# A change to a kernel

A Trainium2 kernel in Tile for eight cores. Each change is traced through the code before it is run; then its result is given, and at the end why.

## The inputs

From the reference program:

~~~python
kernel_name = 'mk_adaln_d1_jaxref_r8_046fdc'
~~~

The reference program's inputs, by name, type and shape, before any split over the cores:

~~~text
L0_attn_hidden_states: bfloat16 [2, 512, 512]
L0_attn_w_qa: bfloat16 [512, 192]
L0_attn_g_qa: bfloat16 [192]
L0_attn_w_qb: bfloat16 [192, 6144]
L0_attn_w_kva: bfloat16 [512, 128]
L0_attn_g_kva: bfloat16 [64]
L0_attn_w_kvb: bfloat16 [64, 8192]
L0_attn_w_o: bfloat16 [4096, 512]
L0_ffn_lora_A: bfloat16 [8, 16, 512]
L0_ffn_lora_B: bfloat16 [8, 512, 16]
L0_ffn_W: bfloat16 [512, 512]
L0_ffn_bias: bfloat16 [512]
L0_ffn_lora_weights: bfloat16 [8]
L0_c: bfloat16 [2, 512]
L0_wmod: bfloat16 [512, 3072]
~~~

## The kernel

This version passes the check below.

~~~python
import numpy as np
import ml_dtypes
import concourse.bass as bass
import concourse.tile as tile
from concourse import mybir
from concourse.libnrt import (
    TRN2_NUM_CORES_PER_NODE,
    PhysicalAddress,
    get_dma_mask_from_physical,
    logical_to_physical_core_id,
)
BF = mybir.dt.bfloat16
F32 = mybir.dt.float32
AF = mybir.ActivationFunctionType
ALU = mybir.AluOpType
NODE = TRN2_NUM_CORES_PER_NODE
QK = 192
LN_EPS = 1e-5
RMS_EPS = 1e-6
def input_shard_spec():
    heads = ("core_b", "hbm")
    return {
        "L0_attn_hidden_states": ("core_a", heads, None),
        "L0_attn_w_qb": (None, heads),
        "L0_attn_w_kvb": (None, heads),
        "L0_attn_w_o": (heads, None),
        "L0_c": ("core_a", None),
    }
def _rope_tables():
    inv = 1.0 / 10000.0 ** (np.arange(0, 64, 2, dtype=np.float32) / 64.0)
    freqs = np.outer(np.arange(512, dtype=np.float32), inv).astype(np.float32)
    emb = np.concatenate([freqs, freqs], -1)
    cos = np.cos(emb)
    sin = np.sin(emb)
    sin[:, :32] *= -1.0
    return cos, sin
def _q_tables():
    cos, sin = _rope_tables()
    c2 = np.concatenate([cos.T, cos.T], 0)
    s2 = np.concatenate([sin.T, sin.T], 0)
    return np.concatenate([c2, s2], 1).astype(ml_dtypes.bfloat16)
def _k_tables():
    cos, sin = _rope_tables()
    return np.concatenate([cos, sin], 1).astype(np.float32)
def _bits(mask):
    return [e for e in range(16) if mask >> e & 1]
def _spread(src, dsts, per):
    taken, out = 0, []
    for d in dsts:
        mine = [e for e in _bits(get_dma_mask_from_physical(src, d)) if not taken >> e & 1][:per]
        assert len(mine) == per
        m = sum(1 << e for e in mine)
        taken |= m
        out.append(m)
    return out
def _chip(arm):
    base = arm.logical - arm.logical % 8
    phys = [logical_to_physical_core_id(lg % NODE, arm.node_id_4 & 1, trn_type="TRN2")
            for lg in range(base, base + 8)]
    return arm.logical % 8, phys
def _send(arm, phys, to, mask, src, dst, sem):
    return bass.RemoteDMATransfer(
        dma_engine_mask=mask, srcs=[src],
        dsts=[bass.Dst(dst, rid=arm.pa.rid, pnc=PhysicalAddress.from_phys(phys[to]).pnc, write_sem=sem)],
        alu_op=bass.HOSTGEN_ALU_COPY)
def kernel(tc, ins, outs):
    from contextlib import ExitStack
    with ExitStack() as st:
        _kernel(st, tc, ins, outs)
def _kernel(st, tc, ins, outs):
    nc = tc.nc
    ET = mybir.EngineType
    x_d = ins["L0_attn_hidden_states"]
    c_d = ins["L0_c"]
    wmod_d = ins["L0_wmod"]
    wqa_d = ins["L0_attn_w_qa"]
    wkva_d = ins["L0_attn_w_kva"]
    gqa_d = ins["L0_attn_g_qa"]
    gkva_d = ins["L0_attn_g_kva"]
    wqb_d = ins["L0_attn_w_qb"]
    wkvb_d = ins["L0_attn_w_kvb"]
    wo_d = ins["L0_attn_w_o"]
    la_d = ins["L0_ffn_lora_A"]
    lb_d = ins["L0_ffn_lora_B"]
    fw_d = ins["L0_ffn_W"]
    fb_d = ins["L0_ffn_bias"]
    lw_d = ins["L0_ffn_lora_weights"]
    out_d = outs[0]
    qt_const = nc.inline_tensor(_q_tables(), name="qtab")
    kt_const = nc.inline_tensor(_k_tables(), name="ktab")
    sb = st.enter_context(tc.sbuf_pool(name="sb", bufs=1))
    psS = st.enter_context(tc.psum_pool(name="psS", bufs=2))
    psA = st.enter_context(tc.psum_pool(name="psA", bufs=2))
    psO = st.enter_context(tc.psum_pool(name="psO", bufs=2))
    def T(shape, dt, name):
        return sb.tile(shape, dt, name=name)
    def PS(dt=F32):
        return psS.tile([128, 1024 if dt == F32 else 2048], dt, name="ps_s", tag="s")
    def PA(dt=F32):
        return psA.tile([128, 512 if dt == F32 else 1024], dt, name="ps_a", tag="a")
    def PO(dt=F32):
        return psO.tile([128, 512 if dt == F32 else 1024], dt, name="ps_o", tag="o")
    x = T([128, 512], BF, "x")
    cT = T([128, 4], BF, "cT")
    wmC = T([128, 4, 512], BF, "wmC")
    wmS = T([128, 4, 512], BF, "wmS")
    wmG = T([128, 4, 512], BF, "wmG")
    wmB = T([128, 4, 1536], BF, "wmB")
    wqa = T([128, 4, 192], BF, "wqa")
    wkva = T([128, 4, 128], BF, "wkva")
    wqb = T([96, 2, 8, 192], BF, "wqb")
    wkvb = T([128, 4, 256], BF, "wkvb")
    wo = T([128, 8, 512], BF, "wo")
    qtab = T([128, 2, 512], BF, "qtab")
    ktab = T([128, 128], F32, "ktab")
    gq_b = T([128, 192], BF, "gq_b")
    gk_b = T([128, 64], BF, "gk_b")
    lA = T([128, 512], BF, "lA")
    lB = [T([128, 8, 16], BF, "lB%d" % i) for i in range(4)]
    fW = T([128, 4, 512], BF, "fW")
    coef = T([128, 1], BF, "coef")
    fb = T([1, 512], BF, "fb")
    snd = T([128, 584], BF, "snd")
    kv = T([128, 4, 584], BF, "kv")
    recv = [T([128, 4, 256], BF, "recv%d" % i) for i in range(2)]
    fin = [T([128, 8, 256], BF, "fin%d" % i) for i in range(2)]
    part = [T([128, 4, 2, 128], BF, "part%d" % i) for i in range(2)]
    res = [T([128, 256], BF, "res%d" % i) for i in range(2)]
    cc = st.enter_context(tc.collective(
        replica_groups=[list(range(8))],
        shared_outs=[kv[:], recv[0][:], recv[1][:], fin[0][:], fin[1][:]], sems=5))
    st.enter_context(tc.manual_schedule(engines={ET.PE, ET.Activation, ET.DVE, ET.Pool, ET.SP}))
    nc.scalar.preload_act_table_set("natural_log_exp_and_others")
    nc.scalar.dma_start(out=cT[:], in_=c_d[0, :].rearrange("(p j) -> p j", p=128))
    wm_v = wmod_d[:, :].rearrange("(p j) f -> p j f", p=128)
    nc.sync.dma_start(out=x[:], in_=x_d[0, :, :])
    nc.sync.dma_start(out=wmS[:], in_=wm_v[:, :, 0:512])
    nc.sync.dma_start(out=wmC[:], in_=wm_v[:, :, 512:1024])
    nc.sync.dma_start(out=wqa[:], in_=wqa_d[:, :].rearrange("(p j) f -> p j f", p=128))
    nc.sync.dma_start(out=wkva[:], in_=wkva_d[:, :].rearrange("(p j) f -> p j f", p=128))
    nc.sync.dma_start(out=wqb[:], in_=wqb_d[:, :].rearrange("(k p) (h c) -> p k h c", p=96, h=8))
    for e in range(2):
        nc.sync.dma_start(out=wkvb[64 * e:64 * e + 64, :, :],
                          in_=wkvb_d[:, :].rearrange("l (r e c) -> e l r c", r=4, e=2)[e])
    nc.sync.dma_start(out=qtab[:], in_=qt_const[:, :].rearrange("p (a t) -> p a t", a=2))
    ident_t = T([128, 128], BF, "ident")
    ident = ident_t[:]
    ones = T([128, 128], BF, "ones")
    nc.vector.memset(ones[:], 1.0)
    nc.gpsimd.affine_select(out=ident, in_=ones[:], pattern=[[-1, 128]], base=0, channel_multiplier=1,
                            compare_op=ALU.is_equal, fill=0.0)
    pid = nc.gpsimd.partition_id()
    nc.gpsimd.dma_start(out=ktab[:], in_=kt_const[bass.ds((pid % 4) * 128, 128), :])
    nc.gpsimd.dma_start(out=gq_b[:], in_=gqa_d[:].partition_broadcast(128))
    nc.gpsimd.dma_start(out=gk_b[:], in_=gkva_d[:].partition_broadcast(128))
    nc.gpsimd.dma_start(out=coef[:], in_=lw_d[:].unsqueeze(1).to_broadcast([8, 16]))
    eps = T([128, 2], F32, "eps")
    nc.vector.memset(eps[:, 0:1], LN_EPS)
    nc.vector.memset(eps[:, 1:2], 1e-18)
    nc.vector.memset(snd[:], 1.0)
    meanm = T([128, 128], BF, "meanm")
    nc.vector.memset(meanm[:], 1.0 / 512)
    sig = T([128, 4], F32, "sig")
    siluT = T([128, 4], BF, "siluT")
    nc.scalar.activation(sig[:], cT[:], AF.Exp, scale=-1.0)
    nc.vector.tensor_scalar(sig[:], sig[:], 1.0, None, ALU.add)
    nc.vector.reciprocal(sig[:], sig[:])
    nc.vector.tensor_tensor(siluT[:], cT[:], sig[:], ALU.mult)
    def h4(ap):
        return ap.rearrange("p (h q) -> p q h", q=4)
    def modcols(ps, n, w):
        for kc in range(4):
            for j in range(4):
                nc.tensor.matmul(ps[:, n + kc:n + kc + 1], lhsT=w(j, kc), rhs=siluT[:, j:j + 1],
                                 start=(j == 0), stop=(j == 3))
    def lnstats(src, tag):
        s6 = T([128, 6], F32, "s6" + tag)
        mv = T([128, 2], F32, "mv" + tag)
        rs = T([128, 1], F32, "rs" + tag)
        nc.vector.bn_stats(s6[:], src)
        nc.vector.bn_aggr(mv[:], s6[:])
        nc.scalar.activation(rs[:], mv[:, 1:2], AF.Ln, bias=eps[:, 0:1])
        nc.scalar.activation(rs[:], rs[:], AF.Exp, scale=-0.5)
        return mv, rs
    mv, rs = lnstats(x[:], "1")
    xn = T([128, 512], BF, "xn")
    xnT = T([128, 4, 128], BF, "xnT")
    hT = T([128, 4, 128], BF, "hT")
    nc.vector.tensor_scalar(xn[:], x[:], mv[:, 0:1], rs[:, 0:1], ALU.subtract, ALU.mult)
    xps = PO(BF)
    for j in range(4):
        nc.tensor.transpose(xps[:, j * 128:(j + 1) * 128], h4(xn[:])[:, j, :], ident)
    nc.scalar.copy(xnT[:], xps[:, 0:512].rearrange("p (j t) -> p j t", j=4))
    ms = PO()
    modcols(ms, 0, lambda j, kc: h4(wmS[:, j, :])[:, kc, :])
    sa = T([128, 4], F32, "sa")
    ca1 = T([128, 4], F32, "ca1")
    nc.vector.tensor_copy(sa[:], ms[:, 0:4])
    mc = PA()
    modcols(mc, 0, lambda j, kc: h4(wmC[:, j, :])[:, kc, :])
    nc.vector.tensor_scalar(ca1[:], mc[:, 0:4], 1.0, None, ALU.add)
    for j in range(4):
        nc.vector.tensor_scalar(hT[:, j, :], xnT[:, j, :], ca1[:, j:j + 1], sa[:, j:j + 1], ALU.mult, ALU.add)
    z = PS()
    for j in range(4):
        nc.tensor.matmul(z[:, 0:192], lhsT=hT[:, j, :], rhs=wqa[:, j, :], start=(j == 0), stop=(j == 3))
    for j in range(4):
        nc.tensor.matmul(z[:, 192:256], lhsT=hT[:, j, :], rhs=wkva[:, j, 0:64], start=(j == 0), stop=(j == 3))
    z2 = PA()
    for j in range(4):
        nc.tensor.matmul(z2[:, 0:64], lhsT=hT[:, j, :], rhs=wkva[:, j, 64:128], start=(j == 0), stop=(j == 3))
    zq, zk, zr = z[:, 0:192], z[:, 192:256], z2[:, 0:64]
    ssq = T([128, 2], F32, "ssq")
    junk = T([128, 256], BF, "junk")
    rinv = T([128, 2], F32, "rinv")
    kin = T([128, 192], BF, "kin")
    qc = T([128, 192], BF, "qc")
    kr1 = T([128, 64], F32, "kr1")
    kr2 = T([128, 64], F32, "kr2")
    nc.scalar.activation(junk[:, 0:192], zq, AF.Square, scale=192.0 ** -0.5, accum_out=ssq[:, 0:1])
    nc.scalar.activation(junk[:, 192:256], zk, AF.Square, scale=64.0 ** -0.5, accum_out=ssq[:, 1:2])
    nc.vector.tensor_tensor(kr1[:], zr, ktab[:, 0:64], ALU.mult)
    nc.vector.tensor_tensor(kr2[:, 0:32], zr[:, 32:64], ktab[:, 64:96], ALU.mult)
    nc.vector.tensor_tensor(kr2[:, 32:64], zr[:, 0:32], ktab[:, 96:128], ALU.mult)
    nc.vector.tensor_tensor(kin[:, 64:128], kr1[:], kr2[:], ALU.add)
    nc.scalar.activation(rinv[:], ssq[:], AF.Ln, bias=eps[:, 1:2])
    nc.scalar.activation(rinv[:], rinv[:], AF.Exp, scale=0.5)
    nc.vector.tensor_scalar(rinv[:], rinv[:], RMS_EPS, None, ALU.add)
    nc.vector.reciprocal(rinv[:], rinv[:])
    nc.vector.scalar_tensor_tensor(
        kin[:].rearrange("p (a c) -> p a c", a=3)[:, 0:3:2, :], zk.unsqueeze(1).to_broadcast([128, 2, 64]),
        rinv[:, 1:2], gk_b[:].unsqueeze(1).to_broadcast([128, 2, 64]), ALU.mult, ALU.mult)
    nc.vector.scalar_tensor_tensor(qc[:], zq, rinv[:, 0:1], gq_b[:], ALU.mult, ALU.mult)
    wqT = T([128, 8, 2, 96], BF, "wqT")
    wkT = T([128, 8, 64], BF, "wkT")
    wvT = T([128, 8, 64], BF, "wvT")
    WA = T([96, 2, 8, 64], BF, "WA")
    WR = T([96, 2, 8, 64], BF, "WR")
    WB = T([96, 2, 8, 64], BF, "WB")
    for k in range(2):
        nc.gpsimd.tensor_copy(WR[:, k, :, :], wqb[:, k, :, 128:192])
        nc.gpsimd.tensor_copy(WB[:, k, :, 0:32], wqb[:, k, :, 160:192])
        nc.gpsimd.tensor_copy(WB[:, k, :, 32:64], wqb[:, k, :, 128:160])
    nc.gpsimd.tensor_copy(snd[:, 512:576], kin[:, 0:64])
    def wq_half(half):
        ps = PS(BF)
        pv = ps[:, 0:768].rearrange("p (h k c) -> p h k c", h=4, k=2)
        for h in range(4):
            for k in range(2):
                nc.tensor.transpose(pv[:, h, k, :], wqb[:, k, 4 * half + h, 0:128], ident[0:96, 0:96])
        return pv
    pv0 = wq_half(0)
    tk = PO(BF)
    for e in range(2):
        nc.tensor.transpose(tk[:, e * 128:e * 128 + 128], kin[:, 64 - 64 * e:192 - 64 * e], ident)
    tq = PO(BF)
    for k in range(2):
        nc.tensor.transpose(tq[0:96, k * 128:(k + 1) * 128], qc[:, k * 96:(k + 1) * 96], ident)
    nc.scalar.copy(snd[:, 256:512], tk[:, 0:256])
    nc.vector.tensor_copy(snd[0:96, 0:256], tq[0:96, 0:256])
    for arm in tc.SwitchCoreId([ET.Pool], n=4 * NODE):
        rank, phys = _chip(arm)
        b0 = rank - rank % 4
        masks = _spread(phys[rank], phys[b0:b0 + 4], 4)
        cc.remote_dma_fused([_send(arm, phys, b0 + j, masks[j], snd[:], kv[:, rank % 4, :], cc.sems[0].sem)
                             for j in range(4)])
    cc.wait_inc(cc.sems[0], 16, acquire=[kv[:]])
    nc.gpsimd.memset(wo[0:1, 0, 0:2], 0.0)
    nc.sync.dma_start(out=wo[:], in_=wo_d[:, :].rearrange("(h p) f -> p h f", p=128))
    nc.sync.dma_start(out=wmG[:], in_=wm_v[:, :, 1024:1536])
    nc.sync.dma_start(out=wmB[:], in_=wm_v[:, :, 1536:3072])
    nc.sync.dma_start(out=fb[:], in_=fb_d[:].unsqueeze(0))
    nc.sync.dma_start(out=fW[:], in_=fw_d[:, :].rearrange("(c p) f -> p c f", p=128))
    for oc in range(4):
        nc.sync.dma_start(out=lB[oc][:], in_=lb_d[:, oc * 128:(oc + 1) * 128, :].rearrange("n p r -> p n r"))
    nc.sync.dma_start(out=lA[:], in_=la_d[:, :, :].rearrange("n r f -> (n r) f"))
    nc.vector.tensor_copy(wqT[:, 0:4, :, :], pv0)
    pv1 = wq_half(1)
    ps = PO(BF)
    for r in range(4):
        nc.tensor.transpose(ps[:, r * 128:(r + 1) * 128], wkvb[:, r, 0:128], ident)
    nc.scalar.copy(wqT[:, 4:8, :, :], pv1)
    nc.vector.tensor_copy(wkT[:], ps[:, 0:512].rearrange("p (h l) -> p h l", h=8))
    mps = PS()
    for k in range(2):
        for h in range(8):
            nc.tensor.matmul(mps[0:96, k * 512 + (h ^ 1) * 64:k * 512 + (h ^ 1) * 64 + 64],
                             lhsT=wqT[:, h, k, :], rhs=wkT[:, h, :], start=True, stop=True)
    for k, cp in ((0, nc.vector.tensor_copy), (1, nc.scalar.copy)):
        cp(WA[:, k, :, :], mps[0:96, k * 512:(k + 1) * 512].rearrange("p (h c) -> p h c", h=8))
    ps = PO(BF)
    for r in range(4):
        nc.tensor.transpose(ps[:, r * 128:(r + 1) * 128], wkvb[:, r, 128:256], ident)
    nc.vector.tensor_copy(wvT[:], ps[:, 0:512].rearrange("p (h l) -> p h l", h=8))
    Q = T([128, 8, 512], BF, "Q")
    O = T([128, 4, 8, 64], BF, "O")
    OT = T([128, 4, 512], BF, "OT")
    L = T([128, 8, 4], F32, "L")
    Wvo = T([128, 4, 512], BF, "Wvo")
    ga = T([128, 4], F32, "ga")
    Ps = {}
    def qcT(k):
        return kv[0:96, :, k * 128:(k + 1) * 128]
    def KT(h, kt):
        return kv[:, kt, 256 + 128 * (h % 2):384 + 128 * (h % 2)]
    def qproj(r):
        t1 = sb.tile([128, 512], BF, name="t1", tag="t1", bufs=2)
        t2 = sb.tile([128, 512], BF, name="t2", tag="t2", bufs=2)
        a, rr, b = PA(), PA(), PO()
        for dst, w in ((rr, WR), (b, WB), (a, WA)):
            for k in range(2):
                nc.tensor.matmul(dst[:], lhsT=w[:, k, 2 * r:2 * r + 2, :].rearrange("p h c -> p (h c)"), rhs=qcT(k),
                                 start=(k == 0), stop=(k == 1))
        nc.vector.tensor_tensor(t1[:], rr[:], qtab[:, 0, :], ALU.mult)
        nc.vector.tensor_tensor(t2[:], b[:], qtab[:, 1, :], ALU.mult)
        nc.scalar.copy(Q[64:128, 2 * r, :], a[64:128, :])
        nc.scalar.copy(Q[0:64, 2 * r + 1, :], a[0:64, :])
        nc.vector.tensor_tensor(Q[0:64, 2 * r, :], t1[0:64, :], t2[0:64, :], ALU.add)
        nc.vector.tensor_tensor(Q[64:128, 2 * r + 1, :], t1[64:128, :], t2[64:128, :], ALU.add)
    def S(h):
        P = sb.tile([128, 4, 512], BF, name="P", tag="P", bufs=3)
        Ps[h] = P
        for half in range(2):
            s = PS()
            for i in range(2):
                kt = 2 * half + i
                nc.tensor.matmul(s[:, i * 512:(i + 1) * 512], lhsT=KT(h, kt), rhs=Q[:, h, :],
                                 start=True, stop=True)
            nc.scalar.activation(P[:, 2 * half:2 * half + 2, :], s[:].rearrange("p (k t) -> p k t", k=2),
                                 AF.Exp, scale=QK ** -0.5)
    def PV(h):
        P = Ps.pop(h)
        o = PO()
        ov = o[:, 0:260].rearrange("p (q f) -> p q f", q=4)
        for qt in range(4):
            for kt in range(4):
                nc.tensor.matmul(ov[:, qt, :], lhsT=P[:, kt, qt * 128:(qt + 1) * 128],
                                 rhs=kv[:, kt, 512:577], start=(kt == 0), stop=(kt == 3))
        nc.vector.reciprocal(L[:, h, :], ov[:, :, 64])
        nc.vector.tensor_tensor(O[:, :, h, :], ov[:, :, 0:64],
                                L[:, h, :].unsqueeze(2).to_broadcast([128, 4, 64]), ALU.mult)
    def otrans(r):
        ps = PO(BF)
        for qt in range(4):
            nc.tensor.transpose(ps[:, qt * 128:(qt + 1) * 128],
                                O[:, qt, 2 * r:2 * r + 2, :].rearrange("p e l -> p (e l)"), ident)
        nc.vector.tensor_copy(OT[:, r, :], ps[:, 0:512])
    def wvo(r):
        ps = PO()
        for e in range(2):
            nc.tensor.matmul(ps[64 * e:64 * e + 64, :], lhsT=wvT[:, 2 * r + e, :], rhs=wo[:, 2 * r + e, :],
                             start=True, stop=True)
        nc.vector.tensor_copy(Wvo[:, r, :], ps[:])
    def gatecol(src, dst, tag):
        sg = T([128, 4], F32, "sg" + tag)
        mg = T([128, 4], F32, "mg" + tag)
        nc.vector.tensor_scalar(sg[:], src, 0.0, 0.5, ALU.is_ge, ALU.subtract)
        nc.scalar.activation(mg[:], src, AF.Abs, scale=2.0)
        nc.vector.scalar_tensor_tensor(dst, mg[:], 0.5, sg[:], ALU.max, ALU.mult)
    def acc(ps, hc, rs):
        for r in rs:
            nc.tensor.matmul(ps[:, 0:512], lhsT=h4(Wvo[:, r, :])[:, hc, :], rhs=OT[:, r, :],
                             start=(r == 0), stop=(r == 3))
    def evac(ps, hc):
        dst = part[hc // 2][:, :, hc % 2, :]
        src = ps[:, 0:512].rearrange("p (j t) -> p j t", j=4)
        if hc % 2 == 0:
            nc.scalar.mul(dst, src, ga[:, hc:hc + 1])
        else:
            nc.vector.tensor_scalar(dst, src, ga[:, hc:hc + 1], None, ALU.mult)
    mods = T([128, 12], F32, "mods")
    cb1 = T([128, 4], F32, "cb1")
    gb = T([128, 4], F32, "gb")
    fbc = T([128, 4], F32, "fbc")
    sbrep = T([128, 4, 128], BF, "sbrep")
    fbrep = T([128, 4, 128], BF, "fbrep")
    dg = T([128, 4, 128], BF, "dg")
    BT = T([128, 512], BF, "BT")
    W2u = T([128, 4, 512], BF, "W2u")
    W2c = T([128, 4, 512], BF, "W2c")
    W2 = T([128, 4, 512], BF, "W2")
    coef2 = T([128, 1], F32, "coef2")
    def mod_ga():
        g = PO()
        modcols(g, 0, lambda j, kc: h4(wmG[:, j, :])[:, kc, :])
        gatecol(g[:, 0:4], ga[:], "a")
    def mod_b():
        m = PO()
        modcols(m, 0, lambda j, kc: h4(wmB[:, j, 0:512])[:, kc, :])
        modcols(m, 4, lambda j, kc: h4(wmB[:, j, 512:1024])[:, kc, :])
        modcols(m, 8, lambda j, kc: wmB[:, j, 1024 + kc * 128:1152 + kc * 128])
        for oc in range(4):
            nc.tensor.matmul(m[:, 12 + oc:13 + oc], lhsT=fb[0:1, oc * 128:(oc + 1) * 128], rhs=ones[0:1, 0:1],
                             start=True, stop=True)
        nc.vector.tensor_copy(mods[:], m[:, 0:12])
        nc.vector.tensor_copy(fbc[:], m[:, 12:16])
        nc.vector.tensor_scalar(cb1[:], mods[:, 4:8], 1.0, None, ALU.add)
        gatecol(mods[:, 8:12], gb[:], "b")
        nc.vector.tensor_scalar(coef2[:], coef[:], 2.0, None, ALU.mult)
        for oc in range(4):
            nc.gpsimd.tensor_scalar(dg[:, oc, :], ident, gb[:, oc:oc + 1], None, ALU.mult)
        nc.gpsimd.tensor_copy(sbrep[:], mods[:, 0:4].unsqueeze(2).to_broadcast([128, 4, 128]))
        nc.gpsimd.tensor_copy(fbrep[:], fbc[:].unsqueeze(2).to_broadcast([128, 4, 128]))
    def w_bt():
        ps = PO()
        for oc in range(4):
            nc.tensor.matmul(ps[:, oc * 128:(oc + 1) * 128], lhsT=lB[oc][:].rearrange("p n r -> p (n r)"),
                             rhs=dg[:, oc, :], start=True, stop=True)
        nc.vector.tensor_scalar(BT[:], ps[:], coef2[:, 0:1], None, ALU.mult)
    def w_eff(kc):
        ps = PO()
        nc.tensor.matmul(ps[:], lhsT=h4(lA[:])[:, kc, :], rhs=BT[:], start=True, stop=False)
        for oc in range(4):
            nc.tensor.matmul(ps[:, oc * 128:(oc + 1) * 128], lhsT=h4(fW[:, oc, :])[:, kc, :],
                             rhs=dg[:, oc, :], start=False, stop=(oc == 3))
        nc.vector.tensor_copy(W2u[:, kc, :], ps[:])
        nc.gpsimd.tensor_scalar(W2c[:, kc, :], W2u[:, kc, :], cb1[:, kc:kc + 1], None, ALU.mult)
    def w_center():
        ps = PO()
        for kc in range(4):
            nc.tensor.matmul(ps[:], lhsT=meanm[:], rhs=W2c[:, kc, :], start=(kc == 0), stop=(kc == 3))
        for kc in range(4):
            nc.vector.tensor_tensor(W2[:, kc, :], W2c[:, kc, :], ps[:], ALU.subtract)
    qproj(0)
    qproj(1)
    S(0)
    S(1)
    PV(0)
    qproj(2)
    S(2)
    PV(1)
    otrans(0)
    wvo(0)
    S(3)
    PV(2)
    qproj(3)
    S(4)
    PV(3)
    otrans(1)
    wvo(1)
    mod_ga()
    S(5)
    PV(4)
    wvo(2)
    mod_b()
    S(6)
    PV(5)
    otrans(2)
    wvo(3)
    w_bt()
    w_eff(0)
    S(7)
    w_eff(1)
    PV(6)
    a01 = [PA(), PA()]
    for hc in range(2):
        acc(a01[hc], hc, range(3))
    PV(7)
    LO, HI = 1e-30, 1e30
    lc = T([128, 32], F32, "lc")
    bad = T([128, 32], BF, "bad")
    flag = T([1, 1], mybir.dt.int32, "flag")
    Lf = L[:].rearrange("p h q -> p (h q)")
    nc.vector.tensor_scalar(lc[:], Lf, LO, HI, ALU.max, ALU.min)
    nc.vector.tensor_tensor(bad[:], lc[:], Lf, ALU.not_equal)
    a23 = [PS(), PS()]
    for hc in range(2):
        acc(a23[hc], 2 + hc, range(3))
    otrans(3)
    bps = PO()
    nc.tensor.matmul(bps[0:1, 0:32], lhsT=ones[:, 0:1], rhs=bad[:], start=True, stop=True)
    nc.vector.tensor_reduce(flag[:], bps[0:1, 0:32], mybir.AxisListType.X, ALU.max)
    for hc in range(4):
        p = (a01 + a23)[hc]
        acc(p, hc, [3])
        evac(p, hc)
    redo = nc.values_load(flag[0:1, 0:1], engines=[ET.PE, ET.Activation, ET.DVE, ET.Pool, ET.SP],
                          min_val=0, max_val=128)
    Pf = T([128, 512], BF, "Pf")
    PfT = T([128, 4, 128], BF, "PfT")
    nmx = T([128, 1], F32, "nmx")
    li = T([128, 1], F32, "li")
    with tc.If(redo != 0, preferred_fallthrough_block=False):
        with tc.For_i(0, 4, 1, hint_engines=()) as r:
            with tc.For_i(0, 4, 1, hint_engines=()) as qt:
                for e in range(2):
                    s = PS()
                    off = 256 + 128 * e
                    nc.tensor.matmul(s[:, 0:512],
                                     lhsT=Q[:].rearrange("p h t -> p (h t)")[:, bass.ds(r * 1024 + qt * 128 + e * 512, 128)],
                                     rhs=kv[:, :, off:off + 128], start=True, stop=True)
                    nc.vector.tensor_reduce(nmx[:], s[:, 0:512], mybir.AxisListType.X, ALU.max)
                    nc.vector.tensor_scalar(nmx[:], nmx[:], -QK ** -0.5, None, ALU.mult)
                    nc.scalar.activation(Pf[:], s[:, 0:512], AF.Exp, scale=QK ** -0.5, bias=nmx[:, 0:1])
                    tp = PO(BF)
                    for kt in range(4):
                        nc.tensor.transpose(tp[:, kt * 128:(kt + 1) * 128], Pf[:, kt * 128:(kt + 1) * 128], ident)
                    nc.vector.tensor_copy(PfT[:], tp[:, 0:512].rearrange("p (k q) -> p k q", k=4))
                    o = PO()
                    for kt in range(4):
                        nc.tensor.matmul(o[:, 0:65], lhsT=PfT[:, kt, :], rhs=kv[:, kt, 512:577],
                                         start=(kt == 0), stop=(kt == 3))
                    nc.vector.reciprocal(li[:], o[:, 64:65])
                    nc.vector.tensor_scalar(
                        O[:].rearrange("p q h l -> p (q h l)")[:, bass.ds(qt * 512 + r * 128 + e * 64, 64)],
                        o[:, 0:64], li[:, 0:1], None, ALU.mult)
        for r in range(4):
            otrans(r)
        for hc in range(4):
            p = PS()
            acc(p, hc, range(4))
            evac(p, hc)
    for half in range(2):
        for arm in tc.SwitchCoreId([ET.Pool], n=4 * NODE):
            rank, phys = _chip(arm)
            b0 = rank - rank % 4
            masks = _spread(phys[rank], phys[b0:b0 + 4], 4)
            cc.remote_dma_fused([_send(arm, phys, b0 + j, masks[j], part[half][:, j, :, :],
                                       recv[half][:, rank % 4, :], cc.sems[1 + half].sem)
                                 for j in range(4)])
    w_eff(2)
    w_eff(3)
    w_center()
    x2v = PO()
    for kc in range(4):
        nc.tensor.matmul(x2v[:], lhsT=sbrep[:, kc, :], rhs=W2u[:, kc, :], start=(kc == 0), stop=False)
    for oc in range(4):
        nc.tensor.matmul(x2v[:, oc * 128:(oc + 1) * 128], lhsT=fbrep[:, oc, :], rhs=dg[:, oc, :],
                         start=False, stop=False)
    x2T = [T([128, 2, 128], BF, "x2T%d" % i) for i in range(2)]
    x2 = T([128, 512], F32, "x2")
    for half in range(2):
        xs = PA()
        for j in range(2):
            nc.tensor.matmul(xs[:, j * 128:(j + 1) * 128], lhsT=h4(x[:])[:, 2 * half + j, :], rhs=ident,
                             start=(j == 0), stop=False)
        cc.wait_inc(cc.sems[1 + half], 16, acquire=[recv[half][:]])
        for s in range(4):
            nc.tensor.matmul(xs[:, 0:256], lhsT=ident, rhs=recv[half][:, s, :], start=False, stop=(s == 3))
        cp = nc.scalar.copy if half == 0 else nc.vector.tensor_copy
        cp(x2T[half][:], xs[:, 0:256].rearrange("p (j t) -> p j t", j=2))
    x2r = PS()
    for dst, first in ((x2r, True), (x2v, False)):
        for j in range(4):
            nc.tensor.matmul(h4(dst[:, 0:512])[:, j, :], lhsT=x2T[j // 2][:, j % 2, :], rhs=ident,
                             start=(first and j == 0), stop=(j == 3))
    mv2, rs2 = lnstats(x2r[:, 0:512], "2")
    nc.scalar.copy(x2[:], x2v[:])
    y = PS()
    for half in range(2):
        for j in range(4):
            nc.tensor.matmul(y[:, half * 512:half * 512 + 256], lhsT=x2T[j // 2][:, j % 2, :],
                             rhs=W2[:, j, half * 256:(half + 1) * 256], start=(j == 0), stop=(j == 3))
    for half in range(2):
        nc.vector.scalar_tensor_tensor(res[half][:], y[:, half * 512:half * 512 + 256], rs2[:, 0:1],
                                       x2[:, half * 256:(half + 1) * 256], ALU.mult, ALU.add)
    for arm in tc.SwitchCoreId([ET.Pool, ET.SP], n=4 * NODE):
        rank, phys = _chip(arm)
        mask = get_dma_mask_from_physical(phys[rank], phys[0])
        mask = sum(1 << e for e in _bits(mask)[:8])
        for half in range(2):
            cc.remote_dma_fused([_send(arm, phys, 0, mask, res[half][:], fin[half][:, rank, :],
                                       cc.sems[3 + half].sem)])
        if rank == 0:
            for half in range(2):
                cc.wait_inc(cc.sems[3 + half], 64, acquire=[fin[half][:]])
                nc.sync.dma_start(
                    out=out_d[:, :, half * 256:(half + 1) * 256].rearrange("b (t p) f -> p (b t) f", p=128),
                    in_=fin[half][:])
~~~

## The check

Each version is built for the chip and then run in the instruction-level simulator with its race detector on. The run must end, and the outputs must be finite and agree with the reference within bounds. A version can fail by a data race, a semaphore race, a deadlock, NaN or inf, wrong values, a read of memory that it has not written, or a refusal by the build. The simulator fills memory that was never written with NaN and refuses most reads of bytes that still belong to an earlier tile. Tile gives a tile its slot at its first write; tiles of one tag take their slots in the order in which the code first writes them, while other ready work may be reordered; a deadlock over slots is found when the kernel is built. The race detector takes semaphore waits and drains, with what follows from them, as order. Queue order serves between TensorE's matmuls and transposes, except in the row-tile case below; on another engine it does not order a compute instruction's write after an earlier compute instruction's read, whatever the distance. It also counts as data races, when nothing orders them, two engines on one PSUM bank and 32-partition quadrant, reads included; two matmuls from different row tiles of one tiling mode into one bank and quadrant; and two Pool instructions in which different Q7 cores both read or both write the same 16 partitions, the cores being counted from each operand's start partition. A wait on an engine's compute instruction covers its earlier compute instructions. Most reads of SBUF or PSUM bytes last written under another tensor's name are refused, padding included.

## Change 1, to the kernel above

~~~diff
--- before.py
+++ after.py
@@ -158,8 +158,6 @@
     nc.vector.memset(eps[:, 0:1], LN_EPS)
     nc.vector.memset(eps[:, 1:2], 1e-18)
     nc.vector.memset(snd[:], 1.0)
-    meanm = T([128, 128], BF, "meanm")
-    nc.vector.memset(meanm[:], 1.0 / 512)
     sig = T([128, 4], F32, "sig")
     siluT = T([128, 4], BF, "siluT")
     nc.scalar.activation(sig[:], cT[:], AF.Exp, scale=-1.0)
@@ -317,17 +315,15 @@
         nc.scalar.copy(Q[0:64, 2 * r + 1, :], a[0:64, :])
         nc.vector.tensor_tensor(Q[0:64, 2 * r, :], t1[0:64, :], t2[0:64, :], ALU.add)
         nc.vector.tensor_tensor(Q[64:128, 2 * r + 1, :], t1[64:128, :], t2[64:128, :], ALU.add)
-    def S(h):
-        P = sb.tile([128, 4, 512], BF, name="P", tag="P", bufs=3)
-        Ps[h] = P
-        for half in range(2):
-            s = PS()
-            for i in range(2):
-                kt = 2 * half + i
-                nc.tensor.matmul(s[:, i * 512:(i + 1) * 512], lhsT=KT(h, kt), rhs=Q[:, h, :],
-                                 start=True, stop=True)
-            nc.scalar.activation(P[:, 2 * half:2 * half + 2, :], s[:].rearrange("p (k t) -> p k t", k=2),
-                                 AF.Exp, scale=QK ** -0.5)
+    def S(h, half):
+        if half == 0:
+            Ps[h] = sb.tile([128, 4, 512], BF, name="P", tag="P", bufs=3)
+        s = PS()
+        for i in range(2):
+            kt = 2 * half + i
+            nc.tensor.matmul(s[:, i * 512:(i + 1) * 512], lhsT=KT(h, kt), rhs=Q[:, h, :], start=True, stop=True)
+        nc.scalar.activation(Ps[h][:, 2 * half:2 * half + 2, :], s[:].rearrange("p (k t) -> p k t", k=2),
+                             AF.Exp, scale=QK ** -0.5)
     def PV(h):
         P = Ps.pop(h)
         o = PO()
@@ -371,36 +367,43 @@
     mods = T([128, 12], F32, "mods")
     cb1 = T([128, 4], F32, "cb1")
     gb = T([128, 4], F32, "gb")
-    fbc = T([128, 4], F32, "fbc")
-    sbrep = T([128, 4, 128], BF, "sbrep")
-    fbrep = T([128, 4, 128], BF, "fbrep")
+    cs = T([128, 4, 2], BF, "cs")
+    fbz = T([128, 4, 2], BF, "fbz")
+    crow = T([2, 512], BF, "crow")
+    rsum = T([2, 128], BF, "rsum")
+    sel = T([2, 128], BF, "sel")
+    zo = T([128, 2], BF, "zo")
     dg = T([128, 4, 128], BF, "dg")
     BT = T([128, 512], BF, "BT")
     W2u = T([128, 4, 512], BF, "W2u")
-    W2c = T([128, 4, 512], BF, "W2c")
     W2 = T([128, 4, 512], BF, "W2")
     coef2 = T([128, 1], F32, "coef2")
+    nc.gpsimd.memset(fbz[:], 0.0)
+    nc.gpsimd.memset(sel[:], 0.0)
+    nc.gpsimd.memset(sel[0:1, :], 1.0)
+    nc.gpsimd.memset(zo[:, 0:1], 0.0)
+    nc.gpsimd.memset(zo[:, 1:2], 1.0)
     def mod_ga():
         g = PO()
         modcols(g, 0, lambda j, kc: h4(wmG[:, j, :])[:, kc, :])
         gatecol(g[:, 0:4], ga[:], "a")
     def mod_b():
         m = PO()
+        modcols(m, 8, lambda j, kc: wmB[:, j, 1024 + kc * 128:1152 + kc * 128])
         modcols(m, 0, lambda j, kc: h4(wmB[:, j, 0:512])[:, kc, :])
         modcols(m, 4, lambda j, kc: h4(wmB[:, j, 512:1024])[:, kc, :])
-        modcols(m, 8, lambda j, kc: wmB[:, j, 1024 + kc * 128:1152 + kc * 128])
         for oc in range(4):
             nc.tensor.matmul(m[:, 12 + oc:13 + oc], lhsT=fb[0:1, oc * 128:(oc + 1) * 128], rhs=ones[0:1, 0:1],
                              start=True, stop=True)
         nc.vector.tensor_copy(mods[:], m[:, 0:12])
-        nc.vector.tensor_copy(fbc[:], m[:, 12:16])
+        nc.vector.tensor_copy(fbz[:, :, 0], m[:, 12:16])
+        gatecol(mods[:, 8:12], gb[:], "b")
         nc.vector.tensor_scalar(cb1[:], mods[:, 4:8], 1.0, None, ALU.add)
-        gatecol(mods[:, 8:12], gb[:], "b")
+        nc.vector.tensor_copy(cs[:, :, 0], mods[:, 0:4])
+        nc.vector.tensor_scalar(cs[:, :, 1], cb1[:], -1.0 / 512, None, ALU.mult)
         nc.vector.tensor_scalar(coef2[:], coef[:], 2.0, None, ALU.mult)
         for oc in range(4):
             nc.gpsimd.tensor_scalar(dg[:, oc, :], ident, gb[:, oc:oc + 1], None, ALU.mult)
-        nc.gpsimd.tensor_copy(sbrep[:], mods[:, 0:4].unsqueeze(2).to_broadcast([128, 4, 128]))
-        nc.gpsimd.tensor_copy(fbrep[:], fbc[:].unsqueeze(2).to_broadcast([128, 4, 128]))
     def w_bt():
         ps = PO()
         for oc in range(4):
@@ -414,47 +417,59 @@
             nc.tensor.matmul(ps[:, oc * 128:(oc + 1) * 128], lhsT=h4(fW[:, oc, :])[:, kc, :],
                              rhs=dg[:, oc, :], start=False, stop=(oc == 3))
         nc.vector.tensor_copy(W2u[:, kc, :], ps[:])
-        nc.gpsimd.tensor_scalar(W2c[:, kc, :], W2u[:, kc, :], cb1[:, kc:kc + 1], None, ALU.mult)
-    def w_center():
+        nc.scalar.mul(W2[:, kc, :], ps[:], cb1[:, kc:kc + 1])
+    def w_rows():
         ps = PO()
         for kc in range(4):
-            nc.tensor.matmul(ps[:], lhsT=meanm[:], rhs=W2c[:, kc, :], start=(kc == 0), stop=(kc == 3))
-        for kc in range(4):
-            nc.vector.tensor_tensor(W2[:, kc, :], W2c[:, kc, :], ps[:], ALU.subtract)
+            nc.tensor.matmul(ps[0:2, :], lhsT=cs[:, kc, :], rhs=W2u[:, kc, :], start=(kc == 0), stop=False)
+        for oc in range(4):
+            nc.tensor.matmul(ps[0:2, oc * 128:(oc + 1) * 128], lhsT=fbz[:, oc, :], rhs=dg[:, oc, :],
+                             start=False, stop=(oc == 3))
+        nc.vector.tensor_copy(crow[:], ps[0:2, :])
     qproj(0)
     qproj(1)
-    S(0)
-    S(1)
+    S(0, 0)
+    S(0, 1)
+    S(1, 0)
     PV(0)
+    S(1, 1)
     qproj(2)
-    S(2)
+    S(2, 0)
     PV(1)
+    S(2, 1)
+    wvo(0)
     otrans(0)
-    wvo(0)
-    S(3)
+    S(3, 0)
     PV(2)
+    S(3, 1)
     qproj(3)
-    S(4)
+    S(4, 0)
     PV(3)
-    otrans(1)
+    S(4, 1)
     wvo(1)
     mod_ga()
-    S(5)
+    otrans(1)
+    S(5, 0)
     PV(4)
+    S(5, 1)
     wvo(2)
     mod_b()
-    S(6)
+    S(6, 0)
     PV(5)
-    otrans(2)
+    S(6, 1)
     wvo(3)
     w_bt()
+    otrans(2)
+    S(7, 0)
+    PV(6)
     w_eff(0)
-    S(7)
+    S(7, 1)
     w_eff(1)
-    PV(6)
     a01 = [PA(), PA()]
     for hc in range(2):
         acc(a01[hc], hc, range(3))
+    a23 = [PS(), None]
+    acc(a23[0], 2, range(3))
     PV(7)
     LO, HI = 1e-30, 1e30
     lc = T([128, 32], F32, "lc")
@@ -463,19 +478,16 @@
     Lf = L[:].rearrange("p h q -> p (h q)")
     nc.vector.tensor_scalar(lc[:], Lf, LO, HI, ALU.max, ALU.min)
     nc.vector.tensor_tensor(bad[:], lc[:], Lf, ALU.not_equal)
-    a23 = [PS(), PS()]
-    for hc in range(2):
-        acc(a23[hc], 2 + hc, range(3))
-    otrans(3)
+    a23[1] = PS()
+    acc(a23[1], 3, range(3))
     bps = PO()
     nc.tensor.matmul(bps[0:1, 0:32], lhsT=ones[:, 0:1], rhs=bad[:], start=True, stop=True)
     nc.vector.tensor_reduce(flag[:], bps[0:1, 0:32], mybir.AxisListType.X, ALU.max)
+    otrans(3)
     for hc in range(4):
-        p = (a01 + a23)[hc]
-        acc(p, hc, [3])
-        evac(p, hc)
+        acc((a01 + a23)[hc], hc, [3])
     redo = nc.values_load(flag[0:1, 0:1], engines=[ET.PE, ET.Activation, ET.DVE, ET.Pool, ET.SP],
-                          min_val=0, max_val=128)
+                          skip_runtime_bounds_check_because="only compared with zero")
     Pf = T([128, 512], BF, "Pf")
     PfT = T([128, 4, 128], BF, "PfT")
     nmx = T([128, 1], F32, "nmx")
@@ -507,26 +519,20 @@
         for r in range(4):
             otrans(r)
         for hc in range(4):
-            p = PS()
-            acc(p, hc, range(4))
-            evac(p, hc)
-    for half in range(2):
-        for arm in tc.SwitchCoreId([ET.Pool], n=4 * NODE):
-            rank, phys = _chip(arm)
-            b0 = rank - rank % 4
-            masks = _spread(phys[rank], phys[b0:b0 + 4], 4)
+            acc((a01 + a23)[hc], hc, range(4))
+    for hc in range(4):
+        evac((a01 + a23)[hc], hc)
+    for arm in tc.SwitchCoreId([ET.Pool], n=4 * NODE):
+        rank, phys = _chip(arm)
+        b0 = rank - rank % 4
+        masks = _spread(phys[rank], phys[b0:b0 + 4], 4)
+        for half in range(2):
             cc.remote_dma_fused([_send(arm, phys, b0 + j, masks[j], part[half][:, j, :, :],
                                        recv[half][:, rank % 4, :], cc.sems[1 + half].sem)
                                  for j in range(4)])
     w_eff(2)
     w_eff(3)
-    w_center()
-    x2v = PO()
-    for kc in range(4):
-        nc.tensor.matmul(x2v[:], lhsT=sbrep[:, kc, :], rhs=W2u[:, kc, :], start=(kc == 0), stop=False)
-    for oc in range(4):
-        nc.tensor.matmul(x2v[:, oc * 128:(oc + 1) * 128], lhsT=fbrep[:, oc, :], rhs=dg[:, oc, :],
-                         start=False, stop=False)
+    w_rows()
     x2T = [T([128, 2, 128], BF, "x2T%d" % i) for i in range(2)]
     x2 = T([128, 512], F32, "x2")
     for half in range(2):
@@ -540,17 +546,27 @@
         cp = nc.scalar.copy if half == 0 else nc.vector.tensor_copy
         cp(x2T[half][:], xs[:, 0:256].rearrange("p (j t) -> p j t", j=2))
     x2r = PS()
-    for dst, first in ((x2r, True), (x2v, False)):
+    x2v = PO()
+    y = PS()
+    for j in range(4):
+        nc.tensor.matmul(h4(x2r[:, 0:512])[:, j, :], lhsT=x2T[j // 2][:, j % 2, :], rhs=ident,
+                         start=(j == 0), stop=(j == 3))
+    rp = PA()
+    for j in range(4):
+        nc.tensor.matmul(rp[0:2, 0:128], lhsT=zo[:], rhs=x2T[j // 2][:, j % 2, :], start=(j == 0), stop=(j == 3))
+    nc.scalar.copy(rsum[:], rp[0:2, 0:128])
+    mv2, rs2 = lnstats(x2r[:, 0:512], "2")
+    nc.tensor.matmul(x2v[:], lhsT=sel[:], rhs=crow[:], start=True, stop=False)
+    for j in range(4):
+        nc.tensor.matmul(h4(x2v[:])[:, j, :], lhsT=x2T[j // 2][:, j % 2, :], rhs=ident,
+                         start=False, stop=(j == 3))
+    nc.scalar.copy(x2[:], x2v[:])
+    for half in range(2):
+        yh = y[:, half * 512:half * 512 + 256]
         for j in range(4):
-            nc.tensor.matmul(h4(dst[:, 0:512])[:, j, :], lhsT=x2T[j // 2][:, j % 2, :], rhs=ident,
-                             start=(first and j == 0), stop=(j == 3))
-    mv2, rs2 = lnstats(x2r[:, 0:512], "2")
-    nc.scalar.copy(x2[:], x2v[:])
-    y = PS()
-    for half in range(2):
-        for j in range(4):
-            nc.tensor.matmul(y[:, half * 512:half * 512 + 256], lhsT=x2T[j // 2][:, j % 2, :],
-                             rhs=W2[:, j, half * 256:(half + 1) * 256], start=(j == 0), stop=(j == 3))
+            nc.tensor.matmul(yh, lhsT=x2T[j // 2][:, j % 2, :],
+                             rhs=W2[:, j, half * 256:(half + 1) * 256], start=(j == 0), stop=False)
+        nc.tensor.matmul(yh, lhsT=rsum[:], rhs=crow[:, half * 256:(half + 1) * 256], start=False, stop=True)
     for half in range(2):
         nc.vector.scalar_tensor_tensor(res[half][:], y[:, half * 512:half * 512 + 256], rs2[:, 0:1],
                                        x2[:, half * 256:(half + 1) * 256], ALU.mult, ALU.add)
~~~

### Trace

1. The hunks, in order.
- `meanm` and its memset go.
- `S(h)` becomes `S(h, half)`; `P` is created at half 0; tag "s" as before.
- `fbc`, `sbrep`, `fbrep` and `W2c` go; `cs`, `fbz`, `crow`, `rsum`, `sel` and `zo` arrive, with five Pool memsets.
- `mod_b` is reordered and fills `fbz[:, :, 0]` and `cs`.
- `w_eff` writes `W2` by `nc.scalar.mul` from PSUM; `w_center` becomes `w_rows`, which writes `crow`.
- The call list interleaves score halves; `a23[0]` is allocated before `PV(7)` and `a23[1]` after it.
- `evac` leaves the loop before `values_load`; `values_load` loses its bounds and gains a skip reason.
- In the `If`, `p = PS()` goes; `acc` writes `(a01 + a23)[hc]`; the four `evac` calls follow the `If`.
- The two send switches merge into one.
- The tail gains `rp`, `rsum`, and matmuls with `sel` and `crow`; `x2v` and `y` move.

2. Removed names. `meanm` was read only in `w_center`, `sbrep`, `fbrep` and `fbc` only in the old `x2v` and `mod_b`, and `W2c` only in `w_eff` and `w_center`. All those readers go. No stale name remains.

3. `S(h, half)`. Is any `P` half read before its write? `S(1, 1)` comes after `PV(0)`, and `PV(1)` after `S(1, 1)` and `S(2, 0)`. `PV(6)` follows `S(7, 0)`, with `S(6, 1)` earlier; `PV(7)` follows `S(7, 1)`. At most two P tiles are live when a third is first written, and there are three slots. Each pair of matmuls fills banks 0 and 1 of its slot (columns 0-511 and 512-1023). The suspicion closes on `PV` always following its second half.

4. New Pool memsets. `sel[:]` and `sel[0:1, :]` both start at partition 0, so core 0 writes partition 0 in each; the second operand lies within the first's core. The `zo` columns are disjoint. `fbz` is set to zero whole, then VectorE writes column 0 of each pair from `m[:, 12:16]`, a cross-engine write after write that Tile tracks. All destinations are SBUF, so Pool may write them.

5. The algebra of the new mean correction. `cs` has column 0 = the shift `mods[:, 0:4]` and column 1 = -cb1/512. `w_rows` gives row 0 = sum of shift times `W2u` plus bias times gate (through `fbz` column 0), and row 1 = -(1/512) sum of cb1 times `W2u`, since `fbz` column 1 is 0. `W2` is cb1 times `W2u`. `zo` is [0, 1], so `rp` row 0 is 0 and row 1 is the sum of x2 over 512 features. `y` then gets x2·W2 minus mean times column sum: the centred product. `x2v` gets row 0 through `sel` = [1; 0] plus x2. The old formula is kept up to bf16 rounding.

6. Accumulation flags in the tail. `x2v` opens with a full 512-column start matmul, then the `h4` columns accumulate with start False. `y` half 0 sits in bank 0 and half 1 in bank 1 of the slot; each opens at j = 0 and ends with `rsum`. In `w_rows` the first matmul covers `ps[0:2, :]` whole, so the later 128-column pieces add. The group order is sound on the PSUM page's rule that a start clears the whole bank for the quadrants written.

7. `mod_b` order. The column groups 8-11, 0-3 and 4-7 share one bank, but each group finishes its four matmuls before the next opens, so a later start clears bits of finished columns only. `gatecol(mods[:, 8:12], ...)` runs after the `mods` copy. This closes.

8. PSUM tag "s" up to the `If`. `PS` takes from `psS` with `bufs=2`, each slot 1024 fp32 = 4 KiB = two banks. After `S(7, 0)` and `S(7, 1)` both slots have held scores; `a23[0]` takes the slot of `S(7, 0)` once its Exp is done, and `a23[1]` takes that of `S(7, 1)`. From then both slots of tag "s" belong to `a23`. The question is where they are given back.

9. The last accesses to `a23`. The old code ran `evac(p, hc)` in the loop before `values_load`, so the tiles ended there. Now that loop holds only `acc((a01 + a23)[hc], hc, [3])`. Inside the `If` stands `acc((a01 + a23)[hc], hc, range(4))`, and after it `evac((a01 + a23)[hc], hc)` for hc 0 to 3. For hc 2 and 3 these write and then read `a23[0]` and `a23[1]`. A release depends on all accessors of the tile, so neither slot is released before the `evac` that follows the `If`.

10. Allocation of tag "s" inside the `If`. Do the unchanged lines between the hunks still ask for a slot? The hunk headers leave old lines 482-506 and new lines 494-518, 25 lines each, untouched. They contain the `For_i` bodies with `s = PS()`, first written by `nc.tensor.matmul(s[:, 0:512], ...)`. First trip, e = 0: a third tile of tag "s" needs one of two slots. Slot 0 is `a23[0]`, slot 1 is `a23[1]`. The write waits for a release that can come only after `evac`, and `evac` is ordered after the `If` that holds this write. That is a cycle.

11. Could another slot serve, or could the branch not matter? `s` has tag "s" by `PS`, and `psA`, `psO` are other pools; PSUM is full at 4 + 2 + 2 = 8 banks. The value of `redo` is only known at run time, while slots are given at build, so the block is scheduled whether or not it is entered. An `If` is a discrete unit whose instructions cannot mix with those outside, and `evac` reads what `acc` writes inside it, so `evac` cannot move ahead. Nothing breaks the cycle.

12. The other tags in the `If`. `a01` likewise holds both `psA` slots across it, but the block takes no `PA()` tile. `tp`, `o` and the `otrans` tiles use `psO`, where `bps` ends at its reduce. Only tag "s" is stuck.

13. Remaining places. The merged switch keeps `sems[1 + half]`, masks and counts, with sends of half 0 before half 1. `values_load` loses only its bounds. Each tail tag holds two live tiles at most: `x2r` and `y` in "s", `rp` after the `xs` pair in "a".

14. Weighing. The arithmetic, flags and new operands hold. The one fault found, `s = PS()` inside the `If` while `a23` keeps both slots until after it, is certain on every schedule and is met at build, before any data is moved. The forecast is a deadlock over slots.

Verdict before the run: it deadlocks (chance of passing: 4 in 100).

### Result

The version deadlocked.

~~~text
concourse.bass_interp.DeadlockException: Deadlock detected!
Tile ps_s_1387 (needed by I-1373, BassTileLoopBlock from kernel.py::496) is waiting for a slot of tag 's' of pool 'psS' (bufs=2); all of that tag's slots are held by ps_s_1316, ps_s_1344.
If the tiles on a line above must be live at the same time, raise bufs= for their tag or give some of them another tag.
Core 0 deadlocked waiting for tile slot ps_s_1387 (space=PSUM, bytes=524288, tag=Some("s_psS_98")) in instruction I-1373
Core 0, ins I-1424, InstMatmult from kernel.py::341 deadlocked waiting for instruction I-1422, InstTensorScalarPtr from kernel.py::516 to complete in instruction I-1424
Core 0, ins I-1424, InstMatmult from kernel.py::341 deadlocked waiting for instruction I-1404, InstTensorScalarPtr from kernel.py::516 to complete in instruction I-1424
Core 0, ins I-1424, InstMatmult from kernel.py::341 deadlocked waiting for instruction I-1417, InstMatmult from kernel.py::513 to start in instruction I-1424
Core 0, ins I-1424, InstMatmult from kernel.py::341 deadlocked waiting for instruction I-1373, BassTileLoopBlock from kernel.py::496 to start in instruction I-1424
Core 0, ins I-1425, InstMatmult from kernel.py::341 deadlocked waiting for instruction I-1424, InstMatmult from kernel.py::341 to start in instruction I-1425
Core 0, ins I-1425, InstMatmult from kernel.py::341 deadlocked waiting for instruction I-1417, InstMatmult from kernel.py::513 to start in instruction I-1425
~~~

## Trying a fix

Steps 8 to 10 found this fault: ps_s_1387, wanted by loop block I-1373, is the `For_i` tile `s`; ps_s_1316 and ps_s_1344 are `a23`. The repair must supply `s` a free slot; tag "o" has one, and `s` uses only 512 columns.

~~~diff
--- before.py
+++ after.py
@@ -497,5 +497,5 @@
             with tc.For_i(0, 4, 1, hint_engines=()) as qt:
                 for e in range(2):
-                    s = PS()
+                    s = PO()
                     off = 256 + 128 * e
                     nc.tensor.matmul(s[:, 0:512],
~~~

No "o" tile is live across the `If`. In the loop `s`, `tp` and `o` alternate over two slots: the Exp reads `s` before `tp` is written, and `o` can take the slot of `s`. The next `s` follows the copy to `PfT`. Each tile fits one bank, and PSUM stays at eight. The remaining risk is a fault in the tail or the merged switch that the build never reached; it looks small. Chance of passing: 87 in 100.

The patched version passed the check.

The run confirms that the build finds slots with `s` in `psO`, and that the tail and the merged switch pass with it; the patched version was not run on a chip. It does not show whether `redo` led into the `If`. The patch cures the fault and keeps the whole change. It gives up separate slots for the redo scores: `s`, `tp` and `o` now share two. The printed code shows no second place to mend.

## Why change 1 failed

A slot goes back only after every access to its tile, and an `If` is ordered as one unit, so a tile first written before the `If`, accessed inside it and used after it keeps its slot throughout it. The rule is Tile's release rule with the code's `bufs=2`. Before the change, `evac(p, hc)` in the loop ahead of `values_load` ended both `a23` tiles, and that protected the unchanged `s = PS()`.

On a chip. The build stops while the instructions are being ordered, so no program exists and nothing reaches a chip.

The trace in hindsight. Steps 9 and 10 decided it, and the gap of 25 lines in step 10 recounts correctly from the hunk headers.

Step 7 is false in "each group finishes its four matmuls": `modcols` issues 16 matmuls per range of four columns, four for each column. Its finding stands, since each column finishes before the next start.

The result bears out step 11: the build orders the block before `redo` has a value. The mean correction of steps 5 and 6 is unchanged in the patched version, which passed. No second fault showed.

To carry over. When a change moves the last use of a pool tile past an `If`, count the tiles of that tag that stay live across it against `bufs`, and look inside it, in unchanged lines too, for other tiles of that tag that need a slot.
